# Reordering of the prologue before the attention units: V-weight transpose moved to another PSUM bank, with Q/K/V projections, bias matmul and evacuations rescheduled on three engines

A Trainium2 kernel in raw Bass, reviewed for correctness before it was run.

## The reference

~~~python
import numpy as np
import jax
import jax.numpy as jnp
def _softmax(x, axis=-1):
    return jax.nn.softmax(x, axis=axis)
def _gelu(x):
    return jax.nn.gelu(x, approximate=True)
def _silu(x):
    return jax.nn.silu(x)
def _sigmoid(x):
    return jax.nn.sigmoid(x)
def _layernorm(x, axis=-1, eps=1e-05):
    m = jnp.mean(x, axis=axis, keepdims=True)
    v = jnp.var(x, axis=axis, keepdims=True)
    return (x - m) / jnp.sqrt(v + eps)
def _scatter_add(tgt, idx, src, axis=0):
    return tgt.at[idx].add(src)
def _segment_sum(src, seg, n):
    return jax.ops.segment_sum(src, seg, n)
kernel_name = 'mk_metaformer_d1_conv_nchw512_r4_11ce72'
def setup_inputs(seed: int=0):
    np.random.seed(seed)
    _w = jnp.asarray
    def _rec_inputs():
        import jax
        import jax.numpy as jnp
        _gk = jax.random.key(seed)
        x = 7.22e-05 + 1 * jax.random.normal(jax.random.fold_in(_gk, 1), (4, 128, 16, 16), jnp.float32)
        return x
    x = _rec_inputs()
    def _L0_conv_setup():
        import jax, jax.numpy as jnp
        import numpy as np
        N_HEADS = 8
        EPS = 1e-05
        key = jax.random.key(seed)
        ks = jax.random.split(key, 5)
        B, C, H, W = (4, 128, 16, 16)
        X = jax.random.normal(ks[0], (B, C, H, W), dtype=jnp.float32)
        gamma = jnp.ones((C,), dtype=jnp.float32)
        beta = jnp.zeros((C,), dtype=jnp.float32)
        Wqkv = jax.random.normal(ks[1], (3 * C, C), dtype=jnp.float32) * 0.02
        bqkv = jnp.zeros((3 * C,), dtype=jnp.float32)
        Wproj = jax.random.normal(ks[2], (C, C), dtype=jnp.float32) * 0.02
        bproj = jnp.zeros((C,), dtype=jnp.float32)
        return {'X': X, 'gamma': gamma, 'beta': beta, 'Wqkv': Wqkv, 'bqkv': bqkv, 'Wproj': Wproj, 'bproj': bproj}
    _L0_conv_all = _L0_conv_setup()
    _L0_conv_in = {k: v for k, v in _L0_conv_all.items() if k in ('gamma', 'beta', 'Wqkv', 'bqkv', 'Wproj', 'bproj')}
    del _L0_conv_all
    def _L0_ffn_setup():
        import jax, jax.numpy as jnp
        import numpy as np
        BLOCK = 16
        NF4_TABLE = jnp.array([-1.0, -0.6961928009986877, -0.5250730514526367, -0.39491748809814453, -0.28444138169288635, -0.18477343022823334, -0.09105003625154495, 0.0, 0.07958029955625534, 0.16093020141124725, 0.24611230194568634, 0.33791524171829224, 0.44070982933044434, 0.5626170039176941, 0.7229568362236023, 1.0], dtype=jnp.float32)
        def _dequant_nf4(qidx, scales):
            w = NF4_TABLE[qidx].reshape(-1, BLOCK) * scales[:, None]
            return w.reshape(qidx.shape)
        key = jax.random.key(seed)
        k1, k2, k3, k4 = jax.random.split(key, 4)
        x = jax.random.normal(k1, (4, 2048, 128), dtype=jnp.float32)
        qidx = jax.random.randint(k2, (128, 128), 0, 16, dtype=jnp.int32)
        scales = jax.random.uniform(k3, (1024,), dtype=jnp.float32)
        W = jax.random.normal(k4, (128, 128), dtype=jnp.float32) * (1.0 / np.sqrt(512.0))
        return {'x': x, 'qidx': qidx, 'scales': scales, 'W': W}
    _L0_ffn_all = _L0_ffn_setup()
    _L0_ffn_in = {k: v for k, v in _L0_ffn_all.items() if k in ('qidx', 'scales', 'W')}
    del _L0_ffn_all
    return {'x': x, 'L0_conv_gamma': _L0_conv_in['gamma'], 'L0_conv_beta': _L0_conv_in['beta'], 'L0_conv_Wqkv': _L0_conv_in['Wqkv'], 'L0_conv_bqkv': _L0_conv_in['bqkv'], 'L0_conv_Wproj': _L0_conv_in['Wproj'], 'L0_conv_bproj': _L0_conv_in['bproj'], 'L0_ffn_qidx': _L0_ffn_in['qidx'], 'L0_ffn_scales': _L0_ffn_in['scales'], 'L0_ffn_W': _L0_ffn_in['W']}
def reference(x, L0_conv_gamma, L0_conv_beta, L0_conv_Wqkv, L0_conv_bqkv, L0_conv_Wproj, L0_conv_bproj, L0_ffn_qidx, L0_ffn_scales, L0_ffn_W):
    import jax
    import jax.numpy as jnp
    def _L0_conv_ref(X, gamma, beta, Wqkv, bqkv, Wproj, bproj):
        import jax, jax.numpy as jnp
        import numpy as np
        N_HEADS = 8
        EPS = 1e-05
        B, C, H, W = X.shape
        hw = H * W
        d3 = 3 * C // N_HEADS
        scale = jnp.sqrt(jnp.asarray(C / N_HEADS, dtype=X.dtype))
        t = X.reshape(B, C, hw).transpose(0, 2, 1)
        mu = jnp.mean(t, axis=-1, keepdims=True)
        var = jnp.var(t, axis=-1, keepdims=True)
        t = (t - mu) * jax.lax.rsqrt(var + EPS) * gamma + beta
        t = t @ Wqkv.T + bqkv
        t = t.reshape(B, hw, N_HEADS, d3).transpose(0, 2, 1, 3)
        Q, K, V = jnp.split(t, 3, axis=-1)
        S = jnp.einsum('bhqd,bhkd->bhqk', Q, K) / scale
        A = jax.nn.softmax(S, axis=-1)
        O = jnp.einsum('bhqk,bhkd->bhqd', A, V)
        O = O.transpose(0, 2, 1, 3).reshape(B, hw, C)
        O = O @ Wproj.T + bproj
        return O.transpose(0, 2, 1).reshape(B, C, H, W)
    def _L0_ffn_ref(x, qidx, scales, W):
        import jax, jax.numpy as jnp
        import numpy as np
        BLOCK = 16
        NF4_TABLE = jnp.array([-1.0, -0.6961928009986877, -0.5250730514526367, -0.39491748809814453, -0.28444138169288635, -0.18477343022823334, -0.09105003625154495, 0.0, 0.07958029955625534, 0.16093020141124725, 0.24611230194568634, 0.33791524171829224, 0.44070982933044434, 0.5626170039176941, 0.7229568362236023, 1.0], dtype=jnp.float32)
        def _dequant_nf4(qidx, scales):
            w = NF4_TABLE[qidx].reshape(-1, BLOCK) * scales[:, None]
            return w.reshape(qidx.shape)
        w_lora = _dequant_nf4(qidx, scales)
        y = jnp.einsum('bsd,od->bso', x, w_lora)
        out = jnp.einsum('bsd,od->bso', y, W)
        return out
    def _gn(v, G=32, eps=1e-05):
        B_, C_, H_, W_ = v.shape
        g = v.reshape(B_, G, C_ // G, H_, W_)
        m = jnp.mean(g, axis=(2, 3, 4), keepdims=True)
        s = jnp.var(g, axis=(2, 3, 4), keepdims=True)
        return ((g - m) / jnp.sqrt(s + eps)).reshape(v.shape)
    def _ln_c(v, eps=1e-06):
        m = jnp.mean(v, axis=1, keepdims=True)
        s = jnp.var(v, axis=1, keepdims=True)
        return (v - m) / jnp.sqrt(s + eps)
    def _ln_t(v, eps=1e-05):
        m = jnp.mean(v, axis=-1, keepdims=True)
        s = jnp.var(v, axis=-1, keepdims=True)
        return (v - m) / jnp.sqrt(s + eps)
    def _to_tokens(v):
        B_, C_, H_, W_ = v.shape
        return v.reshape(B_, C_, H_ * W_).transpose(0, 2, 1)
    def _from_tokens(t, like):
        B_, C_, H_, W_ = like.shape
        return t.transpose(0, 2, 1).reshape(B_, C_, H_, W_)
    x = x + _L0_conv_ref(_ln_c(x), L0_conv_gamma, L0_conv_beta, L0_conv_Wqkv, L0_conv_bqkv, L0_conv_Wproj, L0_conv_bproj)
    t = _to_tokens(x)
    t = t + _L0_ffn_ref(_ln_t(t), L0_ffn_qidx, L0_ffn_scales, L0_ffn_W)
    x = _from_tokens(t, x)
    return x
_drawn_inputs = setup_inputs
def setup_inputs(seed=0):
    import zlib
    import numpy as np
    out = dict(_drawn_inputs(seed))
    spreads = {'L0_conv_gamma': (1.0, 0.6),
     'L0_conv_beta': (0.0, 0.8),
     'L0_conv_bqkv': (0.0, 0.304),
     'L0_conv_bproj': (0.0, 0.1)}
    factors = {'L0_conv_Wqkv': 8.0}
    for name, (base, spread) in spreads.items():
        noise = np.random.default_rng([zlib.crc32(name.encode()), seed]).standard_normal(out[name].shape)
        drawn = base * np.exp(spread * noise) if base else spread * noise
        out[name] = jnp.asarray(drawn.astype(out[name].dtype))
    for name, factor in factors.items():
        out[name] = (out[name] * factor).astype(out[name].dtype)
    return out
~~~

## The kernel before

This version passed the check below.

~~~python
from contextlib import ExitStack
import concourse.bass as bass
from concourse import mybir
ALU = mybir.AluOpType
ACT = mybir.ActivationFunctionType
AX_X = mybir.AxisListType.X
F32 = mybir.dt.float32
I32 = mybir.dt.int32
NF4 = [-1.0, -0.6961928009986877, -0.5250730514526367, -0.39491748809814453, -0.28444138169288635,
       -0.18477343022823334, -0.09105003625154495, 0.0, 0.07958029955625534, 0.16093020141124725,
       0.24611230194568634, 0.33791524171829224, 0.44070982933044434, 0.5626170039176941,
       0.7229568362236023, 1.0]
NF4_BLOCK = 16
EPS_CHANNEL = 1e-6
EPS_ATTN = 1e-5
EPS_FFN = 1e-5
def metaformer_kernel(nc, x, gamma, beta, wqkv, bqkv, wproj, bproj, qidx, scales, wffn, out):
    B, C, HH, WW = x.shape
    T = HH * WW
    NH = 8
    D = C // NH
    P = 128
    NT = T // P
    GH = 4
    R = P // GH
    NG = NH // GH
    NGRP = B * NG
    NB = B * NH
    NJ = T // R
    NE = 12
    L = B - 1
    assert C == P and NT == 2 and D == 16 and T == 256 and R == 2 * D and B == 4
    MROW = (D, 0)
    x_v = x.rearrange("b c h w -> b c (h w)")
    out_v = out.rearrange("b c h w -> b c (h w)")
    col = lambda v: v.rearrange("(c a) -> c a", a=1)
    with ExitStack() as ctx:
        def sb(name, shape, dt=F32):
            return ctx.enter_context(nc.sbuf_tensor(name, shape, dt))
        def pb(name, shape):
            return ctx.enter_context(nc.psum_tensor(name, shape, F32))
        def sem(name):
            return ctx.enter_context(nc.semaphore(name))
        xs = sb("xs", [P, B, T])
        xb = sb("xb", [P, B, T])
        ident, cmat, avg = sb("ident", [P, P]), sb("cmat", [P, P]), sb("avg", [P, P])
        gcol, bcol, bpcol = sb("gcol", [P, 1]), sb("bcol", [P, 1]), sb("bpcol", [P, 1])
        braw, bsum = sb("braw", [P, 3]), sb("bsum", [P, 3])
        mask, ones = sb("mask", [P, NG]), sb("ones", [P, NG])
        bpv = sb("bpv", [P, 1])
        Q, K, V = range(3)
        bqk = sb("bqk", [P, 2, NG])
        wqkv_n = sb("wqkv_n", [P, 3, C])
        wproj_n, wffn_n = sb("wproj_n", [P, C]), sb("wffn_n", [P, C])
        wqk_t = sb("wqk_t", [P, 2, C])
        wv_t = sb("wv_t", [P, C])
        wx_t = sb("wx_t", [P, 2, C])
        wproj_t, wffn_t = wx_t[:, 0, :], wx_t[:, 1, :]
        qidx_i, qidx_f = sb("qidx_i", [P, C], I32), sb("qidx_f", [P, C])
        scale_s = sb("scale_s", [P, C // NF4_BLOCK])
        pick = sb("pick", [P, len(NF4), C])
        lora_s = sb("lora_s", [P, C // NF4_BLOCK, NF4_BLOCK])
        w2_t, w2c_t = sb("w2_t", [P, C]), sb("w2c_t", [P, C])
        wl_t = sb("wl_t", [P, 2, C])
        eps1, eps2 = sb("eps1", [P, 1]), sb("eps2", [P, 1])
        sq1, ln1v, rs1 = sb("sq1", [P, B, T]), sb("ln1v", [P, B, T]), sb("rs1", [P, B, T])
        tc = sb("tc", [P, B, T])
        qt = sb("qt", [P, B, NG, T])
        kt = sb("kt", [P, B, NG, T])
        vp = sb("vp", [P, B, NT, NH, R])
        mx = sb("mx", [P, NB, NT])
        ex = sb("ex", [P, NE, NT, T])
        ob = sb("ob", [P, B, NG, NJ, R])
        rden = sb("rden", [P, B, NJ, NG])
        on = sb("on", [P, B, NJ, NG, D])
        ot = sb("ot", [P, B, T])
        x1c = sb("x1c", [P, B, T])
        sq2, ln2v, rs2 = sb("sq2", [P, B, T]), sb("ln2v", [P, B, T]), sb("rs2", [P, B, T])
        cen = sb("cen", [P, T])
        fr = sb("fr", [P, B, T])
        res = sb("res", [P, B, T])
        S0, S1, S2, E0, E1, OB, MA, MB = (pb(n, [P, 2 * T]) for n in ("S0", "S1", "S2", "E0", "E1", "OB", "MA", "MB"))
        x_in = [sem(f"x_in{b}") for b in range(B)]
        wqk_in, wv_in, gamma_in, beta_in, braw_in, bv_in = (
            sem(n) for n in ("wqk_in", "wv_in", "gamma_in", "beta_in", "braw_in", "bv_in"))
        wproj_in, wffn_in, nf4_in, bproj_in = sem("wproj_in"), sem("wffn_in"), sem("nf4_in"), sem("bproj_in")
        avg_ok, fill_ok, ident_ok, cmat_ok, eps_ok = (sem(n) for n in ("avg_ok", "fill_ok", "ident_ok", "cmat_ok", "eps_ok"))
        vones_ok, mask_ok, bsum_ok, bv_ok, bqk_ok = (sem(n) for n in ("vones_ok", "mask_ok", "bsum_ok", "bv_ok", "bqk_ok"))
        pe_bb, pe_bv, pe_bpv, bpv_ok, xb_ok = (sem(n) for n in ("pe_bb", "pe_bv", "pe_bpv", "bpv_ok", "xb_ok"))
        nf4_step, lora_ok = sem("nf4_step"), sem("lora_ok")
        pe_w, pe_wv, wqk_ok, wv_ok, pe_w2, w2_ok, pe_wx, wx_ok = (
            sem(n) for n in ("pe_w", "pe_wv", "wqk_ok", "wv_ok", "pe_w2", "w2_ok", "pe_wx", "wx_ok"))
        pe_w2c, w2c_ok, pe_wl, wl_ok = (sem(n) for n in ("pe_w2c", "w2c_ok", "pe_wl", "wl_ok"))
        pe_c1, sq1_ok, pe_v1, ln1_ok, rs1_ok, tc_ok = (
            sem(n) for n in ("pe_c1", "sq1_ok", "pe_v1", "ln1_ok", "rs1_ok", "tc_ok"))
        pe_k, pe_q, k_ok, k1_ok, q_ok, pe_v, v_ok = (
            sem(n) for n in ("pe_k", "pe_q", "k_ok", "k1_ok", "q_ok", "pe_v", "v_ok"))
        pe_max, max_ok = sem("pe_max"), sem("max_ok")
        m_in = [sem(f"m_in{g}") for g in range(NGRP)]
        pe_s, ex_ok, pe_av, ob_ok = sem("pe_s"), sem("ex_ok"), sem("pe_av"), sem("ob_ok")
        rden_ok, on_ok, ot_ok = sem("rden_ok"), sem("on_ok"), sem("ot_ok")
        pe_x1, x1_ok, pe_c2, sq2_ok, pe_v2, ln2_ok, rs2_ok = (
            sem(n) for n in ("pe_x1", "x1_ok", "pe_c2", "sq2_ok", "pe_v2", "ln2_ok", "rs2_ok"))
        pe_f, fr_ok, res_ok, stored = (sem(n) for n in ("pe_f", "fr_ok", "res_ok", "stored"))
        cen_ok, late_sq = sem("cen_ok"), sem("late_sq")
        (last_av, last_ob, last_rden, last_on, last_ot, last_c2, last_sq, last_v2, last_ln, last_rs,
         last_x1, last_x1c, last_f, last_fr, last_res) = (sem("last_" + n) for n in (
             "av", "ob", "rden", "on", "ot", "c2", "sq", "v2", "ln", "rs", "x1", "x1c", "f", "fr", "res"))
        UNITS = (NB - 2 * GH) // 2
        FIRST_LATE = NB - 2 * GH
        def max_heads(u):
            return (2 * GH + 2 * u, 2 * GH + 2 * u + 1)
        def exp_heads(u):
            g, r = divmod(u, 2)
            return (GH * g + 2, GH * g + 3) if r == 0 else (GH * g, GH * g + 1)
        EXP_ORDER = [v for u in range(UNITS) for v in exp_heads(u)] + list(range(FIRST_LATE, NB))
        EXP_AT = {v: n for n, v in enumerate(EXP_ORDER)}
        def max_bank(v):
            return (S0, S1, S2, OB)[v % GH] if v < 2 * GH else (S0, S1, S2)[(v - 2 * GH) % 3]
        def max_before(v):
            return v - GH if v < 2 * GH + 3 else v - 3
        def exp_bank(n):
            return (E0, E1)[n % 2] if n < FIRST_LATE else (S0, E0, E1, S1, S2, S0, E0, E1)[n - FIRST_LATE]
        CENTER1, VAR1 = (None, None, None, 0), (None, None, None, 1)
        KQ, VAL = (None, None, 1, 3), (None, 2, 4, 9)
        DIVIDE, PROJ = (5, 8), (6, 9)
        CENTER2, VAR2, GATE = (7, 10), (8, 11), (8,)
        W2, W2C, WL = 5, 7, 11
        LATE_G, LATE_B = NGRP - 3, L - 1
        def av_at(u):
            g, r = divmod(u - 2, 2)
            return g if r == 0 and 0 <= g < LATE_G else None
        def due(units, u):
            return units.index(u) if u in units else None
        def front(b):
            return (E0, E1, E0, OB)[b]
        LA, LX, LG = (E0, S0), (S1, S2), (OB, E1)
        def x1_bank(b):
            return S1 if b == LATE_B else MB
        block = ctx.enter_context(nc.Block())
        @block.sync
        def _(sp):
            sp.dma_start(xs[:, 0, :], x_v[0]).then_inc(x_in[0], 16)
            w_v = wqkv.rearrange("(h p d) c -> p h d c", h=NH, p=3)
            for part in (K, Q):
                sp.dma_start(wqkv_n[:, part, :], w_v[part]).then_inc(wqk_in, 16)
            sp.dma_start(xs[:, 1, :], x_v[1]).then_inc(x_in[1], 16)
            sp.dma_start(wqkv_n[:, V, :], w_v[V]).then_inc(wv_in, 16)
            sp.dma_start(xs[:, 2, :], x_v[2]).then_inc(x_in[2], 16)
            sp.dma_start(wproj_n[:, :], wproj).then_inc(wproj_in, 16)
            sp.dma_start(wffn_n[:, :], wffn).then_inc(wffn_in, 16)
            sp.dma_start(qidx_i[:, :], qidx).then_inc(nf4_in, 16)
            sp.dma_start(scale_s[:, :], scales.rearrange("(o j) -> o j", o=P)).then_inc(nf4_in, 16)
            sp.dma_start(xs[:, 3, :], x_v[3]).then_inc(x_in[3], 16)
            with nc.allow_non_contiguous_dma(reason="the maxima, one element per partition, into rows"):
                for v in range(NB):
                    g, i = divmod(v, GH)
                    b, gi = divmod(g, NG)
                    row = R * i + MROW[gi]
                    sp.wait_ge(max_ok, v + 1)
                    sp.dma_start(qt[row:row + 1, b, gi, :], mx[:, v, :]).then_inc(m_in[g], 16)
            for b in range(L):
                sp.wait_ge(res_ok, b + 1)
                sp.dma_start(out_v[b], res[:, b, :]).then_inc(stored, 16)
            for t in range(NT):
                sp.wait_ge(last_res, t + 1)
                sp.dma_start(out_v[L][:, t * P:(t + 1) * P], res[:, L, t * P:(t + 1) * P]).then_inc(stored, 16)
            sp.wait_ge(stored, 16 * (L + NT))
        @block.gpsimd
        def _(pool):
            pool.wait_ge(fill_ok, 1)
            pool.affine_select(out=cmat[:, :], in_=cmat[:, :], compare_op=ALU.not_equal, fill=1.0 - 1.0 / C, base=0,
                               pattern=[[-1, P]], channel_multiplier=1).then_inc(cmat_ok, 1)
            pool.wait_ge(fill_ok, 2)
            pool.affine_select(out=ident[:, :], in_=ident[:, :], compare_op=ALU.not_equal, fill=1.0, base=0,
                               pattern=[[-1, P]], channel_multiplier=1).then_inc(ident_ok, 1)
            with nc.allow_non_contiguous_dma(reason="small vectors, one element per partition"):
                pool.dma_start(braw[:, V:V + 1], bqkv.rearrange("(h p d a) -> p h d a", h=NH, p=3, a=1)[V]).then_inc(bv_in, 16)
                pool.dma_start(bpcol[:, :], col(bproj)).then_inc(bproj_in, 16)
            pool.memset(vp[:, :, :, :, D:R].rearrange("p b t h r -> p (b t h) r"), 1.0).then_inc(vones_ok, 1)
            pool.wait_ge(nf4_in, 32)
            pool.tensor_copy(qidx_f[:, :], qidx_i[:, :]).then_inc(nf4_step, 1)
            pool.wait_ge(nf4_step, 1)
            for k, value in enumerate(NF4):
                pool.tensor_scalar(pick[:, k, :], qidx_f[:, :], float(k), value, ALU.is_equal, ALU.mult).then_inc(nf4_step, 1)
            pool.wait_ge(bpv_ok, 1)
            for b in range(B):
                pool.wait_ge(x_in[b], 16)
                pool.tensor_scalar(xb[:, b, :], xs[:, b, :], bpv[:, 0:1], None, ALU.add).then_inc(xb_ok, 1)
            n, half = 1 + len(NF4), len(NF4) // 2
            while half:
                pool.wait_ge(nf4_step, n)
                pool.tensor_tensor(pick[:, 0:half, :], pick[:, 0:half, :], pick[:, half:2 * half, :], ALU.add).then_inc(nf4_step, 1)
                n, half = n + 1, half // 2
            pool.wait_ge(nf4_step, n)
            pool.tensor_tensor(lora_s[:, :, :], pick[:, 0, :].rearrange("o (j k) -> o j k", k=NF4_BLOCK),
                               scale_s[:, :].unsqueeze(2).to_broadcast([P, C // NF4_BLOCK, NF4_BLOCK]),
                               ALU.mult).then_inc(lora_ok, 1)
            for b in range(L):
                pool.wait_ge(fr_ok, b + 1)
                pool.tensor_tensor(res[:, b, :], fr[:, b, :], x1c[:, b, :], ALU.add).then_inc(res_ok, 1)
        @block.scalar
        def _(act):
            act.preload_act_table_set("natural_log_exp_and_others")
            with nc.allow_non_contiguous_dma(reason="small vectors, one element per partition"):
                b_v = bqkv.rearrange("(h p d a) -> p h d a", h=NH, p=3, a=1)
                act.dma_start(bcol[:, :], col(beta)).then_inc(beta_in, 16)
                for part in (Q, K):
                    act.dma_start(braw[:, part:part + 1], b_v[part]).then_inc(braw_in, 16)
                act.dma_start(gcol[:, :], col(gamma)).then_inc(gamma_in, 16)
            act.wait_ge(eps_ok, 2)
            def square1(b):
                act.wait_ge(pe_c1, b + 1)
                act.activation(sq1[:, b, :], front(b)[:, 0:T], ACT.Square).then_inc(sq1_ok, 1)
            def rstd1(b):
                act.wait_ge(pe_v1, b + 1)
                act.activation(ln1v[:, b, :], front(b)[:, T:2 * T], ACT.Ln, bias=eps1[:, 0:1], scale=1.0 + EPS_ATTN).then_inc(ln1_ok, 1)
                act.wait_ge(ln1_ok, b + 1)
                act.activation(rs1[:, b, :], ln1v[:, b, :], ACT.Exp, scale=-0.5).then_inc(rs1_ok, 1)
            def keep_q(b):
                act.wait_ge(pe_q, b + 1)
                for gi in range(NG):
                    act.activation(qt[:, b, gi, :], MA[:, T:2 * T], ACT.Identity, bias=bqk[:, Q, gi:gi + 1],
                                   scale=mask[:, gi:gi + 1]).then_inc(q_ok, 1)
            def keep_k1():
                act.wait_ge(pe_k, 2)
                for gi in range(NG):
                    act.activation(kt[:, 1, gi, :], MB[:, 0:T], ACT.Identity, bias=bqk[:, K, gi:gi + 1],
                                   scale=mask[:, gi:gi + 1]).then_inc(k1_ok, 1)
            def keep_v(b):
                act.wait_ge(pe_v, b + 1)
                if b == 0:
                    act.wait_ge(vones_ok, 1)
                act.activation(vp[:, b, :, :, 0:D].rearrange("p t h d -> p (t h) d"),
                               MA[:, 0:T].rearrange("p (x d) -> p x d", d=D), ACT.Copy).then_inc(v_ok, 1)
            def exponential(v):
                n = EXP_AT[v]
                act.wait_ge(pe_s, n + 1)
                if v >= NE:
                    act.wait_ge(pe_av, (v - NE) // GH + 1)
                act.activation(ex[:, v % NE, :, :].rearrange("p t q -> p (t q)"), exp_bank(n)[:, :], ACT.Exp,
                               scale=float(D) ** -0.5).then_inc(ex_ok, 1)
            def square2(b):
                act.wait_ge(pe_c2, b + 1)
                act.activation(sq2[:, b, :], MA[:, 0:T], ACT.Square).then_inc(sq2_ok, 1)
            def rstd2(b):
                act.wait_ge(pe_v2, b + 1)
                act.activation(ln2v[:, b, :], MA[:, T:2 * T], ACT.Ln, bias=eps2[:, 0:1]).then_inc(ln2_ok, 1)
                act.wait_ge(ln2_ok, b + 1)
                act.activation(rs2[:, b, :], ln2v[:, b, :], ACT.Exp, scale=-0.5).then_inc(rs2_ok, 1)
            square1(0)
            rstd1(0)
            square1(1)
            rstd1(1)
            act.wait_ge(bqk_ok, 2)
            keep_q(0)
            square1(2)
            rstd1(2)
            keep_q(1)
            keep_k1()
            act.wait_ge(pe_wx, 1)
            act.activation(wx_t[:, :, :].rearrange("c a o -> c (a o)"), E1[:, 0:T], ACT.Copy).then_inc(wx_ok, 1)
            keep_v(0)
            act.wait_ge(pe_bpv, 1)
            act.wait_ge(bproj_in, 16)
            act.activation(bpv[:, :], MA[:, 0:1], ACT.Identity, bias=bpcol[:, 0:1]).then_inc(bpv_ok, 1)
            for u in range(UNITS):
                for v in exp_heads(u):
                    exponential(v)
                b = due(VAL, u)
                if b is not None:
                    keep_v(b)
                b = due(CENTER1, u)
                if b is not None:
                    square1(b)
                b = due(VAR1, u)
                if b is not None:
                    rstd1(b)
                b = due(KQ, u)
                if b is not None:
                    keep_q(b)
                b = due(CENTER2, u)
                if b is not None:
                    square2(b)
                b = due(VAR2, u)
                if b is not None:
                    rstd2(b)
            for v in range(FIRST_LATE, NB):
                exponential(v)
            rstd2(2)
            def last_square(t):
                act.wait_ge(last_c2, t + 1)
                act.activation(sq2[:, L, t * P:(t + 1) * P], LX[t][:, 0:P], ACT.Square).then_inc(last_sq, 1)
            def last_log(t):
                act.wait_ge(last_v2, t + 1)
                act.activation(ln2v[:, L, t * P:(t + 1) * P], LX[t][:, T:T + P], ACT.Ln, bias=eps2[:, 0:1]).then_inc(last_ln, 1)
            def last_rstd(t):
                act.wait_ge(last_ln, t + 1)
                act.activation(rs2[:, L, t * P:(t + 1) * P], ln2v[:, L, t * P:(t + 1) * P], ACT.Exp, scale=-0.5).then_inc(last_rs, 1)
            last_square(0)
            last_log(0)
            last_square(1)
            last_rstd(0)
            last_log(1)
            last_rstd(1)
        @block.vector
        def _(dve):
            dve.memset(avg[:, :], 1.0 / C).then_inc(avg_ok, 1)
            dve.memset(cmat[:, :], -1.0 / C).then_inc(fill_ok, 1)
            dve.memset(ident[:, :], 0.0).then_inc(fill_ok, 1)
            dve.memset(eps1[:, :], EPS_ATTN * EPS_CHANNEL).then_inc(eps_ok, 1)
            dve.memset(eps2[:, :], EPS_FFN).then_inc(eps_ok, 1)
            dve.wait_ge(ident_ok, 1)
            dve.tensor_reduce(mask[:, :], ident[:, :].rearrange("p (i g d) -> p g i d", i=GH, g=NG), mybir.AxisListType.XY,
                              ALU.add).then_inc(mask_ok, 1)
            for gi in range(NG):
                dve.tensor_reduce(ones[:, gi:gi + 1], ident[:, MROW[gi]:P:R], AX_X, ALU.add).then_inc(mask_ok, 1)
            dve.wait_ge(pe_w, 1)
            dve.tensor_copy(wqk_t[:, :, :].rearrange("c a o -> c (a o)"), S2[:, 0:2 * C]).then_inc(wqk_ok, 1)
            def scale1(b):
                dve.wait_ge(rs1_ok, b + 1)
                if b == 0:
                    dve.wait_ge(gamma_in, 16)
                dve.scalar_tensor_tensor(tc[:, b, :], front(b)[:, 0:T], gcol[:, 0:1], rs1[:, b, :],
                                         ALU.mult, ALU.mult).then_inc(tc_ok, 1)
            def keep_k(b):
                dve.wait_ge(pe_k, b + 1)
                for gi in range(NG):
                    dve.tensor_scalar(kt[:, b, gi, :], MB[:, 0:T], mask[:, gi:gi + 1], bqk[:, K, gi:gi + 1],
                                      ALU.mult, ALU.add).then_inc(k_ok, 1)
            def maximum(v):
                dve.wait_ge(pe_max, v + 1)
                dve.tensor_reduce(mx[:, v, :], max_bank(v)[:, :].rearrange("p (t k) -> p t k", t=NT),
                                  AX_X, ALU.max, negate=True).then_inc(max_ok, 1)
            def turn_o(g):
                b, gi = divmod(g, NG)
                dve.wait_ge(pe_av, g + 1)
                dve.transpose(ob[:, b, gi, :, :].rearrange("p j e -> p (j e)"),
                              OB[:, gi * T:(gi + 1) * T]).then_inc(ob_ok, 1)
            def divide(b):
                dve.wait_ge(ob_ok, NG * (b + 1))
                dve.reciprocal(rden[:, b, :, :], ob[:, b, :, :, D].rearrange("p g j -> p j g")).then_inc(rden_ok, 1)
                dve.wait_ge(rden_ok, b + 1)
                dve.tensor_tensor(on[:, b, :, :, :], ob[:, b, :, :, 0:D].rearrange("p g j d -> p j g d"),
                                  rden[:, b, :, :].unsqueeze(3).to_broadcast([P, NJ, NG, D]), ALU.mult).then_inc(on_ok, 1)
                dve.wait_ge(on_ok, b + 1)
                dve.transpose(ot[:, b, :], on[:, b, :, :, :].rearrange("p j g d -> p (j g d)")).then_inc(ot_ok, 1)
            def keep_x1(b):
                dve.wait_ge(pe_x1, b + 1)
                dve.wait_ge(xb_ok, b + 1)
                dve.tensor_tensor(x1c[:, b, :], x1_bank(b)[:, 0:T], xb[:, b, :], ALU.add).then_inc(x1_ok, 1)
            def scale2(b):
                dve.wait_ge(pe_f, b + 1)
                dve.wait_ge(rs2_ok, b + 1)
                dve.tensor_tensor(fr[:, b, :], MB[:, T:2 * T], rs2[:, b, :], ALU.mult).then_inc(fr_ok, 1)
            dve.wait_ge(pe_bb, 1)
            dve.wait_ge(braw_in, 32)
            dve.tensor_tensor(bsum[:, 0:2], S1[:, 0:2], braw[:, 0:2], ALU.add).then_inc(bsum_ok, 1)
            dve.wait_ge(bsum_ok, 1)
            dve.wait_ge(mask_ok, 3)
            dve.tensor_scalar(bqk[:, Q, :], mask[:, :], bsum[:, Q:Q + 1], None, ALU.mult).then_inc(bqk_ok, 1)
            dve.scalar_tensor_tensor(bqk[:, K, :], mask[:, :], bsum[:, K:K + 1], ones[:, :], ALU.mult, ALU.add).then_inc(bqk_ok, 1)
            scale1(0)
            dve.wait_ge(pe_wv, 1)
            dve.tensor_copy(wv_t[:, :], S2[:, 2 * C:3 * C]).then_inc(wv_ok, 1)
            dve.wait_ge(bqk_ok, 2)
            keep_k(0)
            scale1(1)
            dve.wait_ge(pe_bv, 1)
            dve.wait_ge(bv_in, 16)
            dve.tensor_tensor(bsum[:, V:V + 1], MB[:, T:T + 1], braw[:, V:V + 1], ALU.add).then_inc(bv_ok, 1)
            for v in range(GH):
                maximum(v)
            scale1(2)
            for v in range(GH, 2 * GH):
                maximum(v)
            for u in range(UNITS):
                b = due(GATE, u - 1)
                if b is not None:
                    scale2(b)
                for v in max_heads(u):
                    maximum(v)
                b = due(KQ, u)
                if b is not None:
                    keep_k(b)
                b = due(VAR1, u)
                if b is not None:
                    scale1(b)
                g = av_at(u)
                if g is not None:
                    turn_o(g)
                if u == W2:
                    dve.wait_ge(pe_w2, 1)
                    dve.tensor_copy(w2_t[:, :], OB[:, 0:C]).then_inc(w2_ok, 1)
                b = due(DIVIDE, u)
                if b is not None:
                    divide(b)
                b = due(PROJ, u)
                if b is not None:
                    keep_x1(b)
                if u == W2C:
                    dve.wait_ge(pe_w2c, 1)
                    dve.tensor_copy(w2c_t[:, :], OB[:, 0:C]).then_inc(w2c_ok, 1)
            dve.wait_ge(pe_wl, 1)
            dve.tensor_copy(wl_t[:, :, :].rearrange("c a o -> c (a o)"), OB[:, 0:T]).then_inc(wl_ok, 1)
            turn_o(LATE_G)
            divide(LATE_B)
            scale2(1)
            keep_x1(LATE_B)
            turn_o(LATE_G + 1)
            dve.wait_ge(pe_c2, LATE_B + 1)
            dve.tensor_copy(cen[:, :], MA[:, 0:T]).then_inc(cen_ok, 1)
            dve.wait_ge(cen_ok, 1)
            dve.tensor_tensor(sq2[:, LATE_B, :], cen[:, :], cen[:, :], ALU.mult).then_inc(late_sq, 1)
            H = NJ // NT
            for t in range(NT):
                j = slice(t * H, (t + 1) * H)
                dve.wait_ge(last_av, t + 1)
                dve.transpose(ob[:, L, 1, j, :].rearrange("p j e -> p (j e)"),
                              LA[t][:, 0:P]).then_inc(last_ob, 1)
                dve.wait_ge(last_ob, t + 1)
                dve.wait_ge(ob_ok, NGRP - 1)
                dve.reciprocal(rden[:, L, j, :], ob[:, L, :, j, D].rearrange("p g j -> p j g")).then_inc(last_rden, 1)
                dve.wait_ge(last_rden, t + 1)
                dve.tensor_tensor(on[:, L, j, :, :], ob[:, L, :, j, 0:D].rearrange("p g j d -> p j g d"),
                                  rden[:, L, j, :].unsqueeze(3).to_broadcast([P, H, NG, D]), ALU.mult).then_inc(last_on, 1)
                dve.wait_ge(last_on, t + 1)
                dve.transpose(ot[:, L, t * P:(t + 1) * P], on[:, L, j, :, :].rearrange("p j g d -> p (j g d)")).then_inc(last_ot, 1)
            scale2(2)
            for t in range(NT):
                dve.wait_ge(last_x1, t + 1)
                dve.tensor_tensor(x1c[:, L, t * P:(t + 1) * P], LG[t][:, 0:P], xb[:, L, t * P:(t + 1) * P],
                                  ALU.add).then_inc(last_x1c, 1)
                dve.wait_ge(last_f, t + 1)
                dve.wait_ge(last_rs, t + 1)
                dve.tensor_tensor(fr[:, L, t * P:(t + 1) * P], LG[t][:, T:T + P], rs2[:, L, t * P:(t + 1) * P],
                                  ALU.mult).then_inc(last_fr, 1)
                dve.wait_ge(last_fr, t + 1)
                dve.wait_ge(last_x1c, t + 1)
                dve.tensor_tensor(res[:, L, t * P:(t + 1) * P], fr[:, L, t * P:(t + 1) * P], x1c[:, L, t * P:(t + 1) * P],
                                  ALU.add).then_inc(last_res, 1)
        @block.tensor
        def _(pe):
            free = {}
            def take(bank, sem_, value):
                if bank.name in free:
                    pe.wait_ge(*free[bank.name])
                free[bank.name] = (sem_, value)
            def turn(dst, src):
                return pe.transpose(dst, src, ident[:, :])
            def keep_warm(n):
                for _ in range(n):
                    pe.matmul(S0[:, 0:P // 2], avg[:, :], avg[:, 0:P // 2], start=True, stop=True)
            def center1(b):
                pe.wait_ge(x_in[b], 16)
                if b == L:
                    pe.wait_ge(max_ok, 2 * GH)
                take(front(b), tc_ok, b + 1)
                pe.matmul(front(b)[:, 0:T], cmat[:, :], xs[:, b, :], start=True, stop=True).then_inc(pe_c1, 1)
            def var1(b):
                pe.wait_ge(sq1_ok, b + 1)
                pe.matmul(front(b)[:, T:2 * T], avg[:, :], sq1[:, b, :], start=True, stop=True).then_inc(pe_v1, 1)
            def project_k(b):
                pe.wait_ge(tc_ok, b + 1)
                if b == 1:
                    take(MB, k1_ok, NG)
                else:
                    take(MB, k_ok, NG * max(b, 1))
                pe.matmul(MB[:, 0:T], wqk_t[:, K, :], tc[:, b, :], start=True, stop=True).then_inc(pe_k, 1)
            def project_q(b):
                take(MA, q_ok, NG * (b + 1))
                pe.matmul(MA[:, T:2 * T], wqk_t[:, Q, :], tc[:, b, :], start=True, stop=True).then_inc(pe_q, 1)
            def values_of(b):
                take(MA, v_ok, b + 1)
                for t in range(NT):
                    last = pe.matmul(MA[:, t * C:(t + 1) * C], tc[:, b, t * P:(t + 1) * P],
                                     wv_t[:, :], start=True, stop=True)
                last.then_inc(pe_v, 1)
            def score_max(v, t):
                g, i = divmod(v, GH)
                b, gi = divmod(g, NG)
                r, n = R * i, (D, R)[gi]
                if t == 0:
                    if v >= GH:
                        pe.wait_ge(max_ok, max_before(v) + 1)
                    if i == 0:
                        if b == 1:
                            pe.wait_ge(k1_ok, gi + 1)
                        else:
                            pe.wait_ge(k_ok, NG * max(b - 1, 0) + gi + 1)
                        pe.wait_ge(q_ok, g + 1)
                last = pe.matmul(max_bank(v)[:, t * T:(t + 1) * T], qt[r:r + n, b, gi, t:T:NT], kt[r:r + n, b, gi, :],
                                 start=True, stop=True)
                if t == NT - 1:
                    last.then_inc(pe_max, 1)
            def score_exp(v, t):
                g, i = divmod(v, GH)
                b, gi = divmod(g, NG)
                r, n = R * i, (D + 1, R)[gi]
                at = EXP_AT[v]
                if t == 0:
                    if at % GH == 0:
                        pe.wait_ge(m_in[g], 16 * GH)
                    if at == 0:
                        pe.wait_ge(tc_ok, 3)
                    elif at == 1:
                        pe.wait_ge(wx_ok, 1)
                    elif at < FIRST_LATE:
                        pe.wait_ge(ex_ok, at - 1)
                    elif at == FIRST_LATE:
                        pe.wait_ge(max_ok, NB - 2)
                    elif at < FIRST_LATE + 3:
                        pe.wait_ge(ex_ok, at - 2)
                    elif at < FIRST_LATE + 5:
                        pe.wait_ge(max_ok, NB + at - FIRST_LATE - 4)
                    else:
                        pe.wait_ge(ex_ok, at - 4)
                last = pe.matmul(exp_bank(at)[:, t * T:(t + 1) * T], kt[r:r + n, b, gi, t * P:(t + 1) * P],
                                 qt[r:r + n, b, gi, :], start=True, stop=True)
                if t == NT - 1:
                    last.then_inc(pe_s, 1)
            def weigh(g):
                b, gi = divmod(g, NG)
                pe.wait_ge(ex_ok, GH * (g + 1))
                pe.wait_ge(v_ok, b + 1)
                take(OB, ob_ok, g + 1)
                for t in range(NT):
                    for i in range(GH):
                        last = pe.matmul(OB[R * i:R * i + R, gi * T:(gi + 1) * T], vp[:, b, t, NG * i + gi, :],
                                         ex[:, (GH * g + i) % NE, t, :], start=(t == 0), stop=(t == NT - 1))
                last.then_inc(pe_av, 1)
            def weigh_last(h):
                q = slice(h * P, (h + 1) * P)
                for t in range(NT):
                    for i in range(GH):
                        last = pe.matmul(LA[h][R * i:R * i + R, 0:P], vp[:, L, t, NG * i + 1, :],
                                         ex[:, (NB - GH + i) % NE, t, q], start=(t == 0), stop=(t == NT - 1))
                last.then_inc(last_av, 1)
            def project_o(b):
                pe.wait_ge(ot_ok, b + 1)
                if b == LATE_B:
                    pe.wait_ge(ex_ok, FIRST_LATE + GH)
                take(x1_bank(b), x1_ok, b + 1)
                pe.matmul(x1_bank(b)[:, 0:T], wproj_t, ot[:, b, :], start=True, stop=True).then_inc(pe_x1, 1)
            def center2(b):
                pe.wait_ge(x1_ok, b + 1)
                take(MA, *((late_sq, 1) if b == LATE_B else (sq2_ok, b + 1)))
                pe.matmul(MA[:, 0:T], cmat[:, :], x1c[:, b, :], start=True, stop=True).then_inc(pe_c2, 1)
            def var2(b):
                if b == LATE_B:
                    pe.wait_ge(late_sq, 1)
                else:
                    pe.wait_ge(sq2_ok, b + 1)
                take(MA, rs2_ok, b + 1)
                pe.matmul(MA[:, T:2 * T], avg[:, :], sq2[:, b, :], start=True, stop=True).then_inc(pe_v2, 1)
            def feed(b):
                take(MB, fr_ok, b + 1)
                pe.matmul(MB[:, T:2 * T], w2c_t[:, :], x1c[:, b, :], start=True, stop=True).then_inc(pe_f, 1)
            pe.wait_ge(avg_ok, 1)
            keep_warm(9)
            pe.wait_ge(cmat_ok, 1)
            center1(0)
            pe.wait_ge(wqk_in, 32)
            pe.wait_ge(ident_ok, 1)
            for part in (Q, K):
                last = turn(S2[:, part * C:(part + 1) * C], wqkv_n[:, part, :])
            last.then_inc(pe_w, 1)
            var1(0)
            pe.wait_ge(beta_in, 16)
            pe.wait_ge(wqk_ok, 1)
            for part in (Q, K):
                last = pe.matmul(S1[:, part:part + 1], wqk_t[:, part, :], bcol[:, :], start=True, stop=True)
            last.then_inc(pe_bb, 1)
            pe.wait_ge(wv_in, 16)
            turn(S2[:, 2 * C:3 * C], wqkv_n[:, V, :]).then_inc(pe_wv, 1)
            center1(1)
            keep_warm(3)
            project_k(0)
            project_q(0)
            var1(1)
            pe.wait_ge(wv_ok, 1)
            take(MB, bv_ok, 1)
            pe.matmul(MB[:, T:T + 1], wv_t[:, :], bcol[:, :], start=True, stop=True).then_inc(pe_bv, 1)
            center1(2)
            for t in range(NT):
                for v in range(GH):
                    score_max(v, t)
            var1(2)
            project_k(1)
            project_q(1)
            pe.wait_ge(wproj_in, 16)
            pe.wait_ge(wffn_in, 16)
            take(E1, wx_ok, 1)
            turn(E1[:, 0:C], wproj_n[:, :])
            turn(E1[:, C:2 * C], wffn_n[:, :]).then_inc(pe_wx, 1)
            for t in range(NT):
                for v in (4, 5):
                    score_max(v, t)
            values_of(0)
            for t in range(NT):
                for v in (6, 7):
                    score_max(v, t)
            pe.wait_ge(wx_ok, 1)
            pe.wait_ge(bv_ok, 1)
            take(MA, bpv_ok, 1)
            pe.matmul(MA[:, 0:1], wproj_t, bsum[:, V:V + 1], start=True, stop=True).then_inc(pe_bpv, 1)
            for u in range(UNITS):
                for t in range(NT):
                    for v in max_heads(u):
                        score_max(v, t)
                    for v in exp_heads(u):
                        score_exp(v, t)
                g = av_at(u)
                if g is not None:
                    weigh(g)
                b = due(VAL, u)
                if b is not None:
                    values_of(b)
                b = due(CENTER1, u)
                if b is not None:
                    center1(b)
                b = due(VAR1, u)
                if b is not None:
                    var1(b)
                b = due(KQ, u)
                if b is not None:
                    project_k(b)
                    project_q(b)
                b = due(GATE, u)
                if b is not None:
                    feed(b)
                b = due(PROJ, u)
                if b is not None:
                    project_o(b)
                b = due(CENTER2, u)
                if b is not None:
                    center2(b)
                b = due(VAR2, u)
                if b is not None:
                    var2(b)
                if u == W2:
                    pe.wait_ge(lora_ok, 1)
                    take(OB, w2_ok, 1)
                    pe.matmul(OB[:, 0:C], lora_s[:, :, :].rearrange("o j k -> o (j k)"), wffn_t,
                              start=True, stop=True).then_inc(pe_w2, 1)
                if u == W2C:
                    pe.wait_ge(w2_ok, 1)
                    take(OB, w2c_ok, 1)
                    pe.matmul(OB[:, 0:C], cmat[:, :], w2_t[:, :], start=True, stop=True).then_inc(pe_w2c, 1)
                if u == WL:
                    pe.wait_ge(w2c_ok, 1)
                    take(OB, wl_ok, 1)
                    pe.matmul(OB[:, 0:C], wproj_n[:, :], cmat[:, :], start=True, stop=True)
                    pe.matmul(OB[:, C:2 * C], wproj_n[:, :], w2c_t[:, :], start=True, stop=True).then_inc(pe_wl, 1)
            for t in range(NT):
                for v in range(FIRST_LATE, FIRST_LATE + GH):
                    score_exp(v, t)
            weigh(LATE_G)
            feed(1)
            for t in range(NT):
                for v in range(FIRST_LATE + GH, NB):
                    score_exp(v, t)
            project_o(LATE_B)
            weigh(LATE_G + 1)
            center2(LATE_B)
            pe.wait_ge(xb_ok, B)
            take(OB, last_res, NT)
            feed(LATE_B)
            pe.wait_ge(ex_ok, NB)
            weigh_last(0)
            var2(LATE_B)
            weigh_last(1)
            for t in range(NT):
                pe.matmul(LX[t][:, 0:P], cmat[:, :], xb[:, L, t * P:(t + 1) * P], start=True, stop=False)
            def last_center(t):
                pe.wait_ge(last_ot, t + 1)
                pe.matmul(LX[t][:, 0:P], wl_t[:, 0, :], ot[:, L, t * P:(t + 1) * P], start=False, stop=True).then_inc(last_c2, 1)
            def last_var(t):
                pe.wait_ge(last_sq, t + 1)
                pe.matmul(LX[t][:, T:T + P], avg[:, :], sq2[:, L, t * P:(t + 1) * P], start=True, stop=True).then_inc(last_v2, 1)
            def last_feed(t):
                pe.matmul(LG[t][:, T:T + P], wl_t[:, 1, :], ot[:, L, t * P:(t + 1) * P], start=False, stop=True).then_inc(last_f, 1)
            def last_project(t):
                pe.matmul(LG[t][:, 0:P], wproj_t, ot[:, L, t * P:(t + 1) * P], start=True, stop=True).then_inc(last_x1, 1)
            pe.wait_ge(wl_ok, 1)
            last_center(0)
            for t in range(NT):
                pe.matmul(LG[t][:, T:T + P], w2c_t[:, :], xb[:, L, t * P:(t + 1) * P], start=True, stop=False)
            last_var(0)
            last_center(1)
            last_feed(0)
            last_project(0)
            last_var(1)
            last_feed(1)
            last_project(1)
_INS = ['x', 'L0_conv_gamma', 'L0_conv_beta', 'L0_conv_Wqkv', 'L0_conv_bqkv', 'L0_conv_Wproj', 'L0_conv_bproj',
        'L0_ffn_qidx', 'L0_ffn_scales', 'L0_ffn_W']
def kernel(**inputs):
    import numpy as _np
    import concourse.bacc as _bacc
    from concourse import mybir as _mybir
    from concourse.bass_utils import run_bass_kernel_spmd as _run
    nc = _bacc.Bacc("TRN2", target_bir_lowering=False, num_devices=1)
    arrays, args = {}, []
    for name in _INS:
        a = _np.ascontiguousarray(inputs[name])
        arrays[f"in_{name}_dram"] = a
        args.append(nc.dram_tensor(f"in_{name}_dram", a.shape, _mybir.dt.from_np(a.dtype), kind="ExternalInput").ap())
    shape = inputs['x'].shape
    out = nc.dram_tensor("out_0_dram", shape, _mybir.dt.float32, kind="ExternalOutput").ap()
    metaformer_kernel(nc, *args, out)
    r = _run(nc, [arrays], core_ids=[0])
    return r.results[0]["out_0_dram"]
~~~

## The change

The change shortens the path to the first attention scores. Q is projected before K, and the transpose of the V weights leaves the critical path: it now goes through bank E1 after the first four score maxima have been issued. The V-bias matmul and the first value projection follow it. ScalarE evacuates Q before the second rstd, and VectorE takes two maxima before it copies the V weights.

~~~diff
--- before.py
+++ after.py
@@ -250,18 +250,18 @@
                 act.activation(rs2[:, b, :], ln2v[:, b, :], ACT.Exp, scale=-0.5).then_inc(rs2_ok, 1)
             square1(0)
             rstd1(0)
             square1(1)
-            rstd1(1)
             act.wait_ge(bqk_ok, 2)
             keep_q(0)
+            rstd1(1)
             square1(2)
             rstd1(2)
             keep_q(1)
             keep_k1()
+            keep_v(0)
             act.wait_ge(pe_wx, 1)
             act.activation(wx_t[:, :, :].rearrange("c a o -> c (a o)"), E1[:, 0:T], ACT.Copy).then_inc(wx_ok, 1)
-            keep_v(0)
             act.wait_ge(pe_bpv, 1)
             act.wait_ge(bproj_in, 16)
             act.activation(bpv[:, :], MA[:, 0:1], ACT.Identity, bias=bpcol[:, 0:1]).then_inc(bpv_ok, 1)
             for u in range(UNITS):
@@ -360,21 +360,24 @@
             dve.wait_ge(mask_ok, 3)
             dve.tensor_scalar(bqk[:, Q, :], mask[:, :], bsum[:, Q:Q + 1], None, ALU.mult).then_inc(bqk_ok, 1)
             dve.scalar_tensor_tensor(bqk[:, K, :], mask[:, :], bsum[:, K:K + 1], ones[:, :], ALU.mult, ALU.add).then_inc(bqk_ok, 1)
             scale1(0)
-            dve.wait_ge(pe_wv, 1)
-            dve.tensor_copy(wv_t[:, :], S2[:, 2 * C:3 * C]).then_inc(wv_ok, 1)
             dve.wait_ge(bqk_ok, 2)
             keep_k(0)
             scale1(1)
-            dve.wait_ge(pe_bv, 1)
-            dve.wait_ge(bv_in, 16)
-            dve.tensor_tensor(bsum[:, V:V + 1], MB[:, T:T + 1], braw[:, V:V + 1], ALU.add).then_inc(bv_ok, 1)
-            for v in range(GH):
+            for v in (0, 1):
+                maximum(v)
+            dve.wait_ge(pe_wv, 1)
+            dve.tensor_copy(wv_t[:, :], E1[:, 0:C]).then_inc(wv_ok, 1)
+            for v in (2, 3):
                 maximum(v)
             scale1(2)
             for v in range(GH, 2 * GH):
                 maximum(v)
+                if v == GH + 1:
+                    dve.wait_ge(pe_bv, 1)
+                    dve.wait_ge(bv_in, 16)
+                    dve.tensor_tensor(bsum[:, V:V + 1], MB[:, T:T + 1], braw[:, V:V + 1], ALU.add).then_inc(bv_ok, 1)
             for u in range(UNITS):
                 b = due(GATE, u - 1)
                 if b is not None:
                     scale2(b)
@@ -467,8 +470,9 @@
                 else:
                     take(MB, k_ok, NG * max(b, 1))
                 pe.matmul(MB[:, 0:T], wqk_t[:, K, :], tc[:, b, :], start=True, stop=True).then_inc(pe_k, 1)
             def project_q(b):
+                pe.wait_ge(tc_ok, b + 1)
                 take(MA, q_ok, NG * (b + 1))
                 pe.matmul(MA[:, T:2 * T], wqk_t[:, Q, :], tc[:, b, :], start=True, stop=True).then_inc(pe_q, 1)
             def values_of(b):
                 take(MA, v_ok, b + 1)
@@ -570,34 +574,35 @@
             pe.wait_ge(wqk_ok, 1)
             for part in (Q, K):
                 last = pe.matmul(S1[:, part:part + 1], wqk_t[:, part, :], bcol[:, :], start=True, stop=True)
             last.then_inc(pe_bb, 1)
-            pe.wait_ge(wv_in, 16)
-            turn(S2[:, 2 * C:3 * C], wqkv_n[:, V, :]).then_inc(pe_wv, 1)
             center1(1)
             keep_warm(3)
+            project_q(0)
             project_k(0)
-            project_q(0)
             var1(1)
+            center1(2)
+            for t in range(NT):
+                for v in range(GH):
+                    score_max(v, t)
+            var1(2)
+            project_q(1)
+            project_k(1)
+            pe.wait_ge(wv_in, 16)
+            take(E1, wv_ok, 1)
+            turn(E1[:, 0:C], wqkv_n[:, V, :]).then_inc(pe_wv, 1)
+            for t in range(NT):
+                for v in (4, 5):
+                    score_max(v, t)
             pe.wait_ge(wv_ok, 1)
             take(MB, bv_ok, 1)
             pe.matmul(MB[:, T:T + 1], wv_t[:, :], bcol[:, :], start=True, stop=True).then_inc(pe_bv, 1)
-            center1(2)
-            for t in range(NT):
-                for v in range(GH):
-                    score_max(v, t)
-            var1(2)
-            project_k(1)
-            project_q(1)
+            values_of(0)
             pe.wait_ge(wproj_in, 16)
             pe.wait_ge(wffn_in, 16)
             take(E1, wx_ok, 1)
             turn(E1[:, 0:C], wproj_n[:, :])
             turn(E1[:, C:2 * C], wffn_n[:, :]).then_inc(pe_wx, 1)
-            for t in range(NT):
-                for v in (4, 5):
-                    score_max(v, t)
-            values_of(0)
             for t in range(NT):
                 for v in (6, 7):
                     score_max(v, t)
             pe.wait_ge(wx_ok, 1)
~~~

## The check

The check is the build for the chip, then a run in the instruction-level simulator with its race detector on. The run must end, and the outputs must be finite and agree with the reference within bounds. The ways it can end:

A. it passes
B. a data race: two accesses to the same memory (SBUF, PSUM or DRAM) that nothing orders, a PSUM bank conflict among them
C. a semaphore race: a wait that different increments can meet, or an increment or clear that is not ordered with a wait and can change what the wait sees
D. deadlock or hang: instructions wait on each other for ever, whether the build finds the cycle, the simulator stops, or the run times out
E. NaN or inf turns up in an output or on the way
F. wrong values: finite, but they differ from the reference by more than the check allows
G. a read of memory that was never written or still holds another tile's data, or an access out of bounds
H. the build refuses the kernel: no space, an operand or instruction that the hardware rules do not allow, or a check of the builder such as low-precision accumulation
I. the chip stops the program with an error

## The review, before the run

The risk lies in bank reuse and in new circular waits, so each bank and each engine order was followed from start to unit 0.

**E1, the bank with a new tenant**
- `center1(1)` writes it, ACT squares it, and `var1(1)` waits on `sq1_ok` 2.
- ACT's Ln reads the upper half, and `scale1(1)` reads the lower half after `rs1_ok` 2, raising `tc_ok` to 2.
- `take(E1, wv_ok, 1)` finds `(tc_ok, 2)` stored and waits for it, so both earlier readers are finished before the V transpose.
- DVE copies `E1[:, 0:C]` after `pe_wv`. The wproj/wffn transposes then wait on `wv_ok`, and ACT copies after `pe_wx`.
- `score_exp` at position 1 waits on `wx_ok`. The chain is closed.

**MB, whose order of tenants changed**
- `project_k(0)` is read by `keep_k(0)`, which brings `k_ok` to 2.
- `project_k(1)` waits for `k_ok` 2 and stores `(k1_ok, 2)`. ACT's `keep_k1` reads it.
- `take(MB, bv_ok, 1)` waits for `k1_ok` 2, so the bias matmul cannot meet ACT in the bank.
- DVE reads `MB[:, T:T+1]` after `pe_bv`. `project_k(2)` finds `(bv_ok, 1)`.
- The Trainium skill's PSUM page says that even disjoint columns of one bank and quadrant collide. Every change of engine here has a wait.

**MA**
- `project_q(0)` is followed by `q_ok` 2, then `project_q(1)`, `q_ok` 4, `values_of(0)`, `v_ok` 1, and the bpv matmul. Each step waits through `take`.
- ACT evacuates in that same order: `keep_q(0)`, `keep_q(1)`, `keep_v(0)`, `bpv`.

**S0, S1, S2, OB, E0**
- S2 now holds only the Q/K transposes. PE has waited on `wqk_ok` before `score_max(2)`.
- The DVE bias read of S1 precedes `keep_k(0)`, and `score_max(0)` waits on `k_ok` 1 before any of heads 0 to 3.
- `center1(2)` waits on `tc_ok` 1 before reusing E0. Heads 4 to 7 wait on `max_ok` 1 to 4.
- `center1(3)` still waits for `max_ok` 8 before taking OB.

**Operands**
- `project_q` no longer follows `project_k`, and has gained `pe.wait_ge(tc_ok, b + 1)`.
- `wv_t` is covered by `pe.wait_ge(wv_ok, 1)` before the bias matmul and `values_of(0)`.
- `bqk` and `mask` are ready through `act.wait_ge(bqk_ok, 2)` before `keep_q(0)`.
- `vones_ok` is still awaited in `keep_v(0)`. `bsum[:, V]` is read after `bv_ok`.

**Circular waits: the place that deserves the least trust**
- DVE now stops on `pe_wv` between maxima 1 and 2. Up to that transpose, PE needs `sq1_ok` 3, `tc_ok` 2, `q_ok` 2 and `k_ok` 2, none of which needs maximum 2 or later.
- `sq1_ok` 3 needs ACT past `keep_q(0)` and `rstd1(1)`. Their sources, `pe_q` 1 and `pe_v1` 2, precede `center1(2)` on PE.
- Heads 4 and 5 need only `max_ok` 1 and 2, which DVE raises before the stop.
- DVE next stops on `pe_bv` after maximum 5. PE needs `wv_ok` and `k1_ok` 2 by then. ACT reaches `keep_k1` with `pe_v1` 3, `pe_q` 2 and `pe_k` 2, all issued earlier.
- Heads 6 and 7 need `max_ok` 3 and 4, which come before the `pe_bv` stop.
- `keep_v(0)` before the wx copy matches PE, which issues `values_of(0)` before the wx transposes. The old ACT order would have been safe too, as MA is not retaken until `v_ok`.
- The bpv matmul waits on `wx_ok`, `bv_ok` and `v_ok`, and all three can be met.

**Counts**
Each re-timed semaphore has one incrementing engine, and the totals are unchanged: `q_ok` +2 per batch, `k_ok` 2/4/6 for batches 0, 2 and 3, and `k1_ok` 2. ACT's Ln-to-Exp step keeps its `ln1_ok` wait.

**Numerics and legality**
The operations, shapes and dtypes are the same; only the bank of the fp32 V transpose differs. No open accumulation group spans the moved code.

Chances: A 93%, B 2.5%, C 1%, D 1.5%, E 0.3%, F 1%, G 0.3%, H 0.3%, I 0.1%.

Forecast: A

## The result

The version passed the check.

## An earlier try

An earlier version of this change failed with a data race:

~~~text
PsumBankConflict: PSUM bank conflict (core 0): PE WRITE(S2) and the earlier DVE READ(S2) both use PSUM bank 2, partitions 0-31, and nothing orders them: the earlier instruction is DVE instruction #16 and engine PE is only synchronized with DVE instructions through #14. Two engines may not access one 2048-byte PSUM bank within the same 32-partition quadrant at the same time, reads included and whether or not their bytes overlap (here partitions 0-127 on DVE and 0-127 on PE): the bank is one single-ported RAM per partition and the hardware does not arbitrate. On trn2 the NEFF runs to completion and NRT reports TRAINIUM_NC_ERROR_TYPE_PSUM_COLLISION (NRT_EXEC_COMPLETED_WITH_ERR, code 1004), a colliding read can return corrupted data and a colliding Activation or DVE write is mostly dropped; measured for every pairing of a PE write, an Activation read or write and a DVE read or write in one block, clean across quadrants and across banks. Order the two with a semaphore wait, or put them on different banks. (neuron-cc's scheduler fences such pairs, in a pass concourse does not run; Tile serializes the accesses to each PSUM bank.)
[cut]
~~~

From that version to this one:

~~~diff
--- before.py
+++ after.py
@@ -258,9 +258,9 @@
             rstd1(2)
             keep_q(1)
             keep_k1()
+            keep_v(0)
             act.wait_ge(pe_wx, 1)
             act.activation(wx_t[:, :, :].rearrange("c a o -> c (a o)"), E1[:, 0:T], ACT.Copy).then_inc(wx_ok, 1)
-            keep_v(0)
             act.wait_ge(pe_bpv, 1)
             act.wait_ge(bproj_in, 16)
             act.activation(bpv[:, :], MA[:, 0:1], ACT.Identity, bias=bpcol[:, 0:1]).then_inc(bpv_ok, 1)
@@ -363,19 +363,20 @@
             scale1(0)
             dve.wait_ge(bqk_ok, 2)
             keep_k(0)
-            dve.wait_ge(pe_wv, 1)
-            dve.tensor_copy(wv_t[:, :], S2[:, 2 * C:3 * C]).then_inc(wv_ok, 1)
+            scale1(1)
             for v in (0, 1):
                 maximum(v)
-            scale1(1)
+            dve.wait_ge(pe_wv, 1)
+            dve.tensor_copy(wv_t[:, :], E1[:, 0:C]).then_inc(wv_ok, 1)
             for v in (2, 3):
                 maximum(v)
             scale1(2)
-            dve.wait_ge(pe_bv, 1)
-            dve.wait_ge(bv_in, 16)
-            dve.tensor_tensor(bsum[:, V:V + 1], MB[:, T:T + 1], braw[:, V:V + 1], ALU.add).then_inc(bv_ok, 1)
             for v in range(GH, 2 * GH):
                 maximum(v)
+                if v == GH + 1:
+                    dve.wait_ge(pe_bv, 1)
+                    dve.wait_ge(bv_in, 16)
+                    dve.tensor_tensor(bsum[:, V:V + 1], MB[:, T:T + 1], braw[:, V:V + 1], ALU.add).then_inc(bv_ok, 1)
             for u in range(UNITS):
                 b = due(GATE, u - 1)
                 if b is not None:
@@ -574,8 +575,6 @@
             for part in (Q, K):
                 last = pe.matmul(S1[:, part:part + 1], wqk_t[:, part, :], bcol[:, :], start=True, stop=True)
             last.then_inc(pe_bb, 1)
-            pe.wait_ge(wv_in, 16)
-            turn(S2[:, 2 * C:3 * C], wqkv_n[:, V, :]).then_inc(pe_wv, 1)
             center1(1)
             keep_warm(3)
             project_q(0)
@@ -588,18 +587,21 @@
             var1(2)
             project_q(1)
             project_k(1)
+            pe.wait_ge(wv_in, 16)
+            take(E1, wv_ok, 1)
+            turn(E1[:, 0:C], wqkv_n[:, V, :]).then_inc(pe_wv, 1)
+            for t in range(NT):
+                for v in (4, 5):
+                    score_max(v, t)
             pe.wait_ge(wv_ok, 1)
             take(MB, bv_ok, 1)
             pe.matmul(MB[:, T:T + 1], wv_t[:, :], bcol[:, :], start=True, stop=True).then_inc(pe_bv, 1)
+            values_of(0)
             pe.wait_ge(wproj_in, 16)
             pe.wait_ge(wffn_in, 16)
             take(E1, wx_ok, 1)
             turn(E1[:, 0:C], wproj_n[:, :])
             turn(E1[:, C:2 * C], wffn_n[:, :]).then_inc(pe_wx, 1)
-            for t in range(NT):
-                for v in (4, 5):
-                    score_max(v, t)
-            values_of(0)
             for t in range(NT):
                 for v in (6, 7):
                     score_max(v, t)
~~~

## Which parts matter

Each of these was run through the same check:

- the change without its part at lines 369 to 372 (from `dve.wait_ge(pe_bv, 1)`) of the kernel before: deadlocked ("DeadlockException: Deadlock detected! / simulate(): machine quiescent with 5 timeline(s) still parked — deadlock: /   core 0 I-171: parked on SemWait { wait: SyncWait { sync_type: semaphore, id: 127, ant_name: Some("bpv_ok"), wait_mode: sem_ge_imm, wait_value: Some(1), wait_reg: None }, receive_overhead_ns: 8 }")
- the change without its part at lines 574 to 583 (from `pe.wait_ge(wv_in, 16)`) of the kernel before: deadlocked ("DeadlockException: Deadlock detected! / simulate(): machine quiescent with 20 timeline(s) still parked — deadlock: /   core 0 I-171: parked on SemWait { wait: SyncWait { sync_type: semaphore, id: 127, ant_name: Some("bpv_ok"), wait_mode: sem_ge_imm, wait_value: Some(1), wait_reg: None }, receive_overhead_ns: 8 }")
- the change without its part at lines 589 to 599 (from `project_k(1)`) of the kernel before: read memory that it had not written, or went out of bounds ("RuntimeError: Attempt to read data for sbuf tensor wv_t (id: 24) accessed memory that's uninitialized")

## Why

The change moves the transpose of the V weights from bank S2 to bank E1 and shifts dependent accesses with it. It holds because each reused bank has a wait, and no engine waits for something its partner reaches only after a wait on that engine's own later work.

**S2.** In the earlier try the V transpose still went to S2. DVE copied it after `keep_k(0)`, and PE waited for `wv_ok` only after the first four heads. When `score_max(2)` writes S2, `k_ok` 1 is the latest DVE increment that PE has waited for.

The tool's numbers fit a count from one, waits left out: five memsets, three mask reductions, the `wqk_t` copy, `bsum`, two `bqk`, `scale1(0)` (#13), the two writes of `keep_k(0)` (#14 and #15), the `wv_t` copy (#16). `k_ok` 1 covers #14, so the copy was open.

The kernel before was safe because the copy stood ahead of `keep_k(0)`, and `pe.wait_ge(wv_ok, 1)` ahead of the scores. Now the last DVE reader of S2 before the scores is the `wqk_t` copy, closed by `pe.wait_ge(wqk_ok, 1)`.

**E1.** `take(E1, wv_ok, 1)` waits for the stored `(tc_ok, 2)`. `scale1(1)` raises that after its own read, and it follows ACT's reads through `rs1_ok`. `take(E1, wx_ok, 1)` then waits for `wv_ok` 1. Neither `take` is the sole cover of its pair: PE has already waited for `tc_ok` 2 in `project_q(1)`, and for `wv_ok` 1 ahead of the bias matmul.

**MB.** `project_k(1)` stores `(k1_ok, 2)`, and `take(MB, bv_ok, 1)` waits for it before the bias matmul. DVE reads after `pe_bv`, and `project_k(2)` waits for `bv_ok`.

**Where DVE stops.** PE order is heads 0–3, V transpose, heads 4–5, bias matmul. DVE order is maxima 0–1, V copy, maxima 2–5, bias add. Heads 4 and 5 need `max_ok` 1 and 2, raised before DVE waits for `pe_wv`.

- With lines 369–372 left as they were, DVE waits for `pe_bv` before maximum 0. On PE, head 4 waits for `max_ok` 1 ahead of the bias matmul. DVE waits for PE and PE for DVE: a deadlock. That mixture also has no `wv_t` copy, so PE's later wait for `wv_ok` could not have been met either.
- With lines 574–583 left as they were, PE waits for `wv_ok` before head 0. DVE's V copy stands after maximum 0, which needs `pe_max` 1 from head 0. That too is a deadlock.

In both, the tool line shows the wait for `bpv_ok`, which stands in Pool's code and is downstream. The cycles are read from the code.

**`wv_t`.** With lines 589–599 left as they were, no V transpose is issued, and PE has no wait for `wv_ok` before `values_of(0)`. The run reported an uninitialised read of `wv_t`. In the passing version `pe.wait_ge(wv_ok, 1)` covers both the bias matmul and `values_of(0)`.

**`tc` for Q.** `project_q` now comes before `project_k` in the prologue, so it can no longer lean on the latter's wait. For batch 0 `take(MA, ...)` waits for nothing, as MA is fresh. The added `pe.wait_ge(tc_ok, b + 1)` is then all that orders the matmul after `scale1(0)`. Without it the read is unordered (not run).

**Not settled.** No run isolates the ACT reordering, the Q-before-K swap or the added `tc_ok` wait. The left-out runs mix old and new placements, so they show that the parts depend on each other rather than what each line is worth. No timing is shown.

## On a chip

The pass shows order and values in the simulator only; no chip run or timing is shown. The Trainium skill's PSUM page says the chip does not arbitrate two engines in one bank and quadrant, so a chip run rests on the same `take` and semaphore waits that the race detector accepted.

## The review in hindsight

The forecast was right. Two steps decided it. The first was following the stored pair in each `take`: `(tc_ok, 2)` for E1 and `(k1_ok, 2)` for MB. The second was the passage on circular waits, which set DVE's stops against PE's order with numbers: "Heads 4 and 5 need only `max_ok` 1 and 2, which DVE raises before the stop."

The runs with a part left out bear out that choice of least trusted place. Two of the three deadlocked, each time because a DVE stop and a PE wait no longer fitted together. The third read `wv_t` unwritten, but it lacks the V transpose as well as the wait, so it does not isolate `pe.wait_ge(wv_ok, 1)` ahead of `values_of(0)`.

The review also closed S2, the bank where the earlier try failed, by naming `wqk_ok` before `score_max(2)`. Its wording there is loose: "S2 now holds only the Q/K transposes" is true of the weight transposes, but heads such as 2 and 6 still use the bank for their scores. The conclusion stands.

## What to carry to other kernels

When an evacuation moves later on its engine, look for waits elsewhere that covered it only because the instruction that raises their semaphore used to stand after it. In the earlier try `k_ok` 1 stopped protecting S2 once the copy moved behind `keep_k(0)`. When work is reordered on two in-order engines, write both orders side by side and check, for each wait, that no stop of the partner ahead of the awaited instruction needs work that stands behind that wait. Leaving out a part of one engine's reordering deadlocked in two of the runs above.
